# A change to a kernel

A Trainium2 kernel in Tile for eight cores. Each change is traced through the code before it is run; then its result is given, and at the end why.

## The inputs

From the reference program:

~~~python
kernel_name = 'mk_early_fusion_d1_tok_img1024_r4_94a5b7'
~~~

The reference program's inputs, by name, type and shape, before any split over the cores:

~~~text
x: bfloat16 [64, 3, 96, 96]
txt: bfloat16 [64, 77, 256]
L0_tok_W: bfloat16 [256, 768]
L0_tok_b: bfloat16 [256]
L0_tok_cls_token: bfloat16 [1, 1, 256]
L0_tok_pos_enc: bfloat16 [1, 37, 256]
L0_attn_Wq: bfloat16 [256, 256]
L0_attn_bq: bfloat16 [256]
L0_attn_Wk: bfloat16 [256, 256]
L0_attn_bk: bfloat16 [256]
L0_attn_Wv: bfloat16 [256, 256]
L0_attn_bv: bfloat16 [256]
L0_attn_Wo: bfloat16 [256, 256]
L0_attn_bo: bfloat16 [256]
L0_ffn_gate_w: bfloat16 [8, 256]
L0_ffn_w_gate: bfloat16 [8, 128, 256]
L0_ffn_w_up: bfloat16 [8, 128, 256]
L0_ffn_w_down: bfloat16 [8, 256, 128]
~~~

## The kernel

This version passes the check below.

~~~python
from concourse import bass, mybir
from concourse.libnrt import (
    PhysicalAddress,
    get_dma_mask_from_physical,
    logical_to_physical_core_id,
)
BF = mybir.dt.bfloat16
F32 = mybir.dt.float32
ACT = mybir.ActivationFunctionType
OP = mybir.AluOpType
AX = mybir.AxisListType
ENG = mybir.EngineType
NB = 8
T = 114
GB = 4
GT = GB * T
PT = 2 * T
EPS = 1e-5
EVEN = [(0, 114, 0)]
ODD = [(64, 114, 0), (0, 64, 50)]
PIECES = [(0, 2), (2, 2), (4, 1), (5, 1), (6, 1), (7, 1)]
def input_shard_spec():
    cores = ("core_a", "core_b", "hbm")
    return {
        "x": (cores, None, None, None),
        "txt": (cores, None, None),
        "L0_ffn_w_gate": (cores, None, None),
        "L0_ffn_w_up": (cores, None, None),
        "L0_ffn_w_down": (cores, None, None),
    }
def engines(src, dst):
    mask = get_dma_mask_from_physical(src, dst)
    while bin(mask).count("1") > 8:
        mask &= mask - 1
    return mask
def phys_of(arm, rank):
    return logical_to_physical_core_id(
        arm.logical - arm.logical % 8 + rank, arm.node_id_4, trn_type="TRN2"
    )
ORDER = [
    3, 2, 1, 0, 12, 24, 16, 13, 23, 11, 15, 18, 17, 14, 21, 20, 19, 22, 27, 29, 28, 34, 30, 35, 38,
    36, 32, 37, 31, 33, 40, 39, 5, 9, 41, 10, 4, 7, 8, 42, 136, 43, 6, 74, 137, 25, 44, 26, 138,
    139, 45, 46, 47, 141, 51, 75, 59, 48, 57, 76, 142, 140, 49, 60, 50, 145, 55, 143, 58, 79, 198,
    144, 56, 52, 61, 77, 146, 147, 260, 200, 78, 80, 62, 199, 81, 203, 83, 63, 149, 201, 262, 53,
    150, 82, 261, 70, 54, 204, 202, 265, 151, 64, 71, 84, 263, 65, 152, 266, 153, 264, 72, 156, 85,
    73, 154, 66, 207, 157, 269, 67, 267, 155, 158, 87, 86, 205, 68, 206, 159, 88, 162, 69, 89, 161,
    209, 160, 210, 90, 208, 163, 91, 94, 148, 268, 92, 211, 96, 164, 93, 212, 272, 271, 95, 165,
    213, 166, 270, 97, 167, 214, 215, 99, 168, 98, 100, 169, 216, 218, 217, 170, 219, 171, 220, 101,
    273, 221, 180, 172, 102, 274, 222, 173, 181, 275, 174, 178, 103, 175, 182, 104, 179, 176, 276,
    223, 277, 177, 183, 224, 105, 280, 184, 225, 106, 282, 107, 189, 279, 226, 190, 281, 108, 191,
    227, 192, 283, 185, 109, 228, 193, 186, 194, 229, 118, 196, 110, 230, 119, 197, 111, 112, 116,
    120, 113, 363, 231, 121, 285, 114, 117, 115, 122, 187, 232, 123, 364, 188, 195, 124, 284, 233,
    125, 127, 126, 346, 278, 133, 358, 236, 128, 347, 360, 129, 237, 130, 234, 241, 286, 131, 359,
    132, 348, 242, 287, 134, 351, 135, 349, 288, 352, 334, 243, 289, 244, 361, 327, 335, 245, 329,
    235, 246, 240, 290, 238, 322, 328, 247, 239, 291, 339, 323, 248, 330, 341, 340, 292, 249, 251,
    362, 350, 324, 252, 293, 253, 250, 353, 257, 254, 325, 256, 294, 331, 255, 295, 354, 258, 326,
    296, 365, 259, 304, 298, 336, 305, 299, 355, 382, 366, 303, 332, 306, 297, 383, 307, 342, 300,
    302, 367, 308, 337, 375, 377, 309, 343, 333, 376, 387, 310, 338, 378, 389, 301, 388, 384, 311,
    312, 390, 319, 344, 385, 313, 356, 314, 345, 315, 418, 316, 318, 317, 368, 386, 379, 357, 320,
    369, 370, 391, 321, 372, 371, 406, 419, 373, 411, 407, 413, 374, 412, 394, 414, 396, 395, 408,
    397, 399, 409, 401, 400, 415, 398, 380, 410, 402, 392, 381, 403, 420, 404, 393, 421, 416, 405,
    422, 417, 423,
]
ENGINE = {
    31: "ACT", 32: "ACT", 33: "ACT", 35: "ACT", 36: "ACT", 39: "ACT", 45: "ACT", 46: "ACT",
    49: "ACT", 50: "ACT", 56: "DVE", 85: "POOL", 88: "DVE", 132: "DVE", 146: "POOL", 150: "DVE",
    194: "ACT", 208: "POOL", 209: "POOL", 255: "DVE", 256: "ACT", 270: "POOL", 271: "POOL",
    317: "ACT", 318: "DVE", 338: "DVE", 362: "DVE", 374: "DVE", 379: "DVE", 386: "DVE", 398: "DVE",
    403: "DVE", 410: "DVE",
}
class Graph:
    def __init__(self):
        self.ops = []
    def add(self, eng, dur, fn, deps=(), prio=0.0, take=None, give=None, use=None):
        if use is None:
            use = [(t, b) for t in (take, give) if t is not None for b in range(2)]
        deps = tuple(d for d in deps if d is not None)
        self.ops.append((eng, dur, fn, deps, prio, take, give, tuple(use)))
        return len(self.ops) - 1
    def issue(self):
        done, n = set(), len(self.ops)
        for i in ORDER or range(n):
            eng, _, fn, deps, _, _, _, _ = self.ops[i]
            assert done.issuperset(deps)
            done.add(i)
            if fn is None:
                continue
            if isinstance(eng, str):
                fn()
            else:
                fn(ENGINE.get(i, eng[0]))
        assert len(done) == n
def kernel(tc, ins, outs):
    nc = tc.nc
    x, txt = ins["x"], ins["txt"]
    W, bt, cls, pos = (ins["L0_tok_" + n] for n in ("W", "b", "cls_token", "pos_enc"))
    Wq, bq, Wk, bk, Wv, bv, Wo, bo = (
        ins["L0_attn_" + n] for n in ("Wq", "bq", "Wk", "bk", "Wv", "bv", "Wo", "bo")
    )
    gw, wg, wu, wd = (ins["L0_ffn_" + n] for n in ("gate_w", "w_gate", "w_up", "w_down"))
    out = outs[0]
    V, S, P, PE, SP = nc.vector, nc.scalar, nc.gpsimd, nc.tensor, nc.sync
    with (
        tc.sbuf_pool(name="cst", bufs=1) as cp,
        tc.sbuf_pool(name="work", bufs=2) as wp,
        tc.sbuf_pool(name="deep", bufs=4) as dp,
        tc.psum_pool(name="ps", bufs=2) as pp,
        tc.tile_pool(name="scratch", bufs=1, space=bass.MemoryType.DRAM) as rp,
    ):
        tiles = {}
        copy = {"ACT": S.copy, "DVE": V.tensor_copy}
        def bank():
            return pp.tile([128, 512], F32, name="F", bufs=4)
        def bank16():
            return pp.tile([128, 1024], BF, name="F", bufs=4)
        def banks2():
            return pp.tile([128, 2, 512], F32, name="Y", bufs=2)
        h2 = cp.tile([T, NB, 256], F32, name="h2")
        res = [cp.tile([T, c, 256], BF, name=f"res{n}") for n, (_, c) in enumerate(PIECES)]
        G = [cp.tile([T, 8, c, 256], BF, name=f"G{n}") for n, (_, c) in enumerate(PIECES)]
        mine = cp.tile([128, 768], BF, name="mine")
        every = cp.tile([128, 8, 768], BF, name="every")
        xsT = cp.tile([128, 2, NB, T], BF, name="xsT")
        xnat, xT = [], []
        h = cp.tile([T + 1, NB, 256], BF, name="h")
        Wn = [cp.tile([128, 768], BF, name=f"Wn{t}") for t in range(2)]
        for g in range(2):
            xnat.append(cp.tile([72, 16, 6, 16], BF, name=f"xnat{g}"))
            xT.append(cp.tile([128, 3, 2, GB, 64], BF, name=f"xT{g}"))
        def load_x(eng, g):
            eng.dma_start(
                out=xnat[g][:].rearrange("r p n q -> r (p n q)"),
                in_=x[g * GB : (g + 1) * GB]
                .rearrange("b c h w -> (b c h w)")
                .rearrange("(r f) -> r f", f=1536),
            )
        load_x(SP, 0)
        for t in range(2):
            S.dma_start(out=Wn[t][:], in_=W[t * 128 : (t + 1) * 128, :])
        ident = cp.tile([128, 128], BF, name="ident")
        P.memset(ident[:], 0.0)
        P.affine_select(
            out=ident[:], in_=ident[:], compare_op=OP.not_equal, fill=1.0, base=0,
            pattern=[[-1, 128]], channel_multiplier=1,
        )
        for g in range(2):
            P.memset(xT[g][:, :, :, :, 0:1], 0.0)
            P.memset(xT[g][:, :, :, :, 37:64], 0.0)
        pb = cp.tile([97, 256], BF, name="pb")
        V.memset(pb[32:64, :], 0.0)
        V.memset(pb[64:97, :], 0.0)
        P.dma_start(out=pb[0:37, :], in_=pos[0])
        P.dma_start(out=pb[64:65, :], in_=cls[0])
        P.dma_start(out=pb[96:97, :], in_=bt[:].unsqueeze(0))
        he = h[:].rearrange("t (g two) d -> t two g d", two=2)
        te = txt.rearrange("(g two) t d -> two t g d", two=2)
        SP.dma_start(out=he[37:114, 0], in_=te[0])
        SP.dma_start(out=he[0:64, 1], in_=te[1, 13:77])
        SP.dma_start(out=he[101:114, 1], in_=te[1, 0:13])
        load_x(SP, 1)
        zer = cp.tile([128, 512], BF, name="zer")
        V.memset(zer[:], 0.0)
        bk1 = cp.tile([128, 256], BF, name="bk1")
        V.memset(bk1[:], 0.0)
        V.memset(bk1[0:1, :], 1.0)
        bqn = cp.tile([128, 2], BF, name="bqn")
        bvb = cp.tile([T, 256], BF, name="bvb")
        wqn = cp.tile([128, 4, 2, 256], BF, name="wqn")
        def load_w(i, w):
            SP.dma_start(out=wqn[:, i], in_=w.rearrange("(t p) f -> p t f", p=128))
        load_w(1, Wk)
        load_w(2, Wv)
        SP.dma_start(out=bk1[1:2, :], in_=bk[:].unsqueeze(0))
        load_w(0, Wq)
        SP.dma_start(out=bvb[:], in_=bv[:].partition_broadcast(T))
        SP.dma_start(out=bqn[:], in_=bq.rearrange("(j p) -> p j", p=128))
        load_w(3, Wo)
        gwn = cp.tile([8, 256], BF, name="gwn")
        fn = cp.tile([128, 3, 256], BF, name="fn")
        bor = cp.tile([128, 2], BF, name="bor")
        SP.dma_start(out=gwn[:], in_=gw[:])
        SP.dma_start(out=bor[:], in_=bo.rearrange("(j p) -> p j", p=128))
        SP.dma_start(out=fn[:, 0, :], in_=wg[0])
        SP.dma_start(out=fn[:, 1, :], in_=wu[0])
        SP.dma_start(
            out=fn[:, 2, :].rearrange("p (t i) -> p t i", t=2),
            in_=wd[0].rearrange("(t p) i -> p t i", p=128),
        )
        SP.dma_start(out=h[T : T + 1], in_=bo[:].partition_broadcast(NB).unsqueeze(0))
        warm = cp.tile([128, 1], F32, name="warm")
        S.activation(out=warm[:], in_=zer[:, 0:1], func=ACT.Exp)
        sel = cp.tile([97, 2, 64], BF, name="sel")
        P.memset(sel[:], 0.0)
        P.affine_select(
            out=sel[:], in_=sel[:], compare_op=OP.not_equal, fill=1.0, base=0,
            pattern=[[0, 2], [-1, 64]], channel_multiplier=1,
        )
        P.memset(sel[64:65, :, 0:1], 1.0)
        P.memset(sel[96:97, :, 1:37], 1.0)
        ones = cp.tile([128, PT], BF, name="ones")
        V.memset(ones[:], 1.0)
        mhalf = cp.tile([128, 2], F32, name="mhalf")
        V.memset(mhalf[:], -0.5)
        neg1 = cp.tile([128, 1], F32, name="neg1")
        V.memset(neg1[:], -1.0)
        WpT = cp.tile([128, 6, 256], BF, name="WpT")
        wT = cp.tile([128, 2, 3, 256], BF, name="wT")
        woT = cp.tile([128, 2, 272], BF, name="woT")
        def mm(n, cols):
            return n * max(cols, 110) * 0.000525
        def on_act(cols):
            return 0.05 + cols * 0.00084
        def on_dve(cols):
            return 0.07 + cols * 0.00105
        gr = Graph()
        add = gr.add
        def load(t):
            return add("DMA", t, None)
        vxs = [cp.tile([T, 2, 16, 17], BF, name=f"vx{i}") for i in range(4)]
        hm = cp.tile([128, 8], BF, name="hm")
        kvm = cp.tile([128, 2, 8, 17], BF, name="kvm")
        idx = cp.tile([T + 1, T], BF, name="idx")
        iot = cp.tile([128, 8], F32, name="iot")
        def heads():
            P.memset(hm[:], 1.0)
            P.affine_select(
                out=hm[:], in_=hm[:], compare_op=OP.is_ge, fill=0.0, base=0,
                pattern=[[-16, 8]], channel_multiplier=1,
            )
            P.affine_select(
                out=hm[:], in_=hm[:], compare_op=OP.is_ge, fill=0.0, base=15,
                pattern=[[16, 8]], channel_multiplier=-1,
            )
            for j in range(2):
                P.tensor_copy(kvm[:, j], hm[:].unsqueeze(2).to_broadcast([128, 8, 17]))
        def ident_ones():
            P.affine_select(
                out=idx[:], in_=ident[0 : T + 1, 0:T], compare_op=OP.is_ge, fill=1.0, base=T - 1,
                pattern=[[0, T]], channel_multiplier=-1,
            )
        def numbers():
            for e in range(8):
                P.memset(iot[:, e : e + 1], float(e))
        for e, t in (("POOL", 5.15), ("DVE", 1.9), ("ACT", 2.9), ("PE", 0.83)):
            add(e, t, None, [], -99)
        c_vx = [
            add("POOL", 0.14, lambda i=i: P.memset(vxs[i][:, :, :, 16:17], 1.0), [], 20 + i) for i in range(4)
        ]
        c_kvm = add("POOL", 0.9, heads, [], 21)
        c_idx = add("POOL", 0.23, ident_ones, [], 22)
        c_iot = add("POOL", 0.24, numbers, [], 23)
        d_x = [load(2.65), load(6.05)]
        d_w, d_pb = [load(3.3), load(4.35)], load(6.2)
        d_txt = [load(4.2), load(4.7)]
        d_q, d_k, d_v, d_o = load(7.2), load(6.4), load(6.8), load(8.2)
        d_bias, d_g, d_fn = load(7.2), load(8.25), load(10.2)
        bqs = cp.tile([128, 2, 2], F32, name="bqs")
        c_bq = [
            add("POOL", 0.15, lambda: P.tensor_scalar(
                out=bqs[:, 0], in0=bqn[:], scalar1=-1.0, scalar2=0.0, op0=OP.mult, op1=OP.add
            ), [d_bias]),
            add("POOL", 0.15, lambda: P.tensor_scalar(
                out=bqs[:, 1], in0=bqn[:], scalar1=1.0, scalar2=1.0, op0=OP.mult, op1=OP.add
            ), [d_bias]),
        ]
        def warm_up():
            t = bank()
            for i in range(5):
                PE.matmul(t[:], lhsT=zer[:, 0:128], rhs=zer[:], start=True, stop=True)
        o = add("PE", 3.0, warm_up, take=("F", "warm"), prio=-99)
        add("PE", 0.0, None, [o], give=("F", "warm"), prio=-99)
        o_xT = [[], []]
        def x_tokens(g, prio):
            xs = cp.tile([72, 6, 16, 16], BF, name=f"xperm{g}")
            def permute():
                V.tensor_copy(xs[:], xnat[g][:].rearrange("r p n q -> r n p q"))
            def transposes(ph, slot):
                def fn():
                    pt = tiles[slot] = bank16()
                    for nw in range(6):
                        PE.transpose(
                            pt[:, nw * 72 : (nw + 1) * 72],
                            xs[:, nw, ph * 8 : ph * 8 + 8, :].rearrange("r p q -> r (p q)"),
                            ident[0:72, 0:72],
                        )
                return fn
            def evac(ph, c, slot):
                def fn(e):
                    src = tiles[slot][:, 0:432].rearrange(
                        "f (nw b c nh) -> f c b nh nw", nw=6, b=GB, c=3
                    )
                    dst = xT[g][:, c, ph, :, 1:37].rearrange("f b (nh nw) -> f b nh nw", nw=6)
                    copy[e](dst, src[:, c])
                return fn
            a = add("DVE", 0.47, permute, [d_x[g]], prio)
            for ph in range(2):
                slot = ("F", f"x{g}{ph}")
                b = add("PE", 0.4, transposes(ph, slot), [a], prio, take=slot)
                for c in range(3):
                    o_xT[g].append(
                        add(("DVE", "ACT"), (0.215, 0.171), evac(ph, c, slot), [b], prio, give=slot)
                    )
        x_tokens(0, 0)
        o_W = []
        def patch_weights(t):
            slot = ("F", f"W{t}")
            def transposes():
                pt = tiles[slot] = bank16()
                for q in range(6):
                    PE.transpose(
                        pt[:, q * 128 : (q + 1) * 128], Wn[t][:, q * 128 : (q + 1) * 128], ident[:]
                    )
            def evac(e):
                copy[e](
                    WpT[:, :, t * 128 : (t + 1) * 128],
                    tiles[slot][:, 0:768].rearrange("p (q d) -> p q d", q=6),
                )
            a = add("PE", mm(6, 128), transposes, [d_w[t]], 0, take=slot)
            o_W.append(add(("DVE", "ACT"), (0.465, 0.691), evac, [a], 0, give=slot))
        patch_weights(0)
        patch_weights(1)
        x_tokens(1, 6)
        o_wT = {}
        def attn_weights(i, prio, dep, eng):
            slot = ("F", f"wT{i}")
            def transposes():
                pt = tiles[slot] = bank16()
                for k in range(2):
                    for t in range(2):
                        o = (k * 2 + t) * 128
                        PE.transpose(
                            pt[:, o : o + 128], wqn[:, i, t, k * 128 : (k + 1) * 128], ident[:]
                        )
            def evac(e):
                copy[e](
                    wT[:, :, i, :] if i < 3 else woT[:, :, 0:256],
                    tiles[slot][:, 0:512].rearrange("p (k o) -> p k o", k=2),
                )
            a = add("PE", mm(4, 128), transposes, [dep], prio, take=slot)
            o_wT[i] = add(("ACT", "DVE"), (0.478, 0.331), evac, [a], prio, give=slot)
        attn_weights(1, 0, d_k, "ACT")
        attn_weights(2, 0, d_v, "ACT")
        attn_weights(0, 0, d_q, "DVE")
        attn_weights(3, 0, d_o, "ACT")
        gT = cp.tile([128, 2, 16], BF, name="gT")
        cb = cp.tile([128, 8], F32, name="cb")
        gs = cp.tile([8, 6], F32, name="gs")
        gm = cp.tile([8, 2], F32, name="gm")
        gc = cp.tile([8, 256], F32, name="gc")
        gp = cp.tile([8, 512], BF, name="gp")
        bow = cp.tile([128, 2, T], BF, name="bow")
        def split(dst, src, n):
            V.tensor_copy(dst[..., 0:n], src)
            V.tensor_tensor(out=dst[..., n : 2 * n], in0=src, in1=dst[..., 0:n], op=OP.subtract)
        gate_rows = [
            ("POOL", 0.3, lambda: P.tensor_copy(bow[:], bor[:].unsqueeze(2).to_broadcast([128, 2, T]))),
            ("DVE", 0.335, lambda: V.bn_stats(out=gs[:], in_=gwn[:])),
            ("DVE", 0.075, lambda: V.bn_aggr(out=gm[:], in_=gs[:])),
            ("POOL", 0.15, lambda: P.tensor_scalar(
                out=gm[:, 1:2], in0=gm[:, 0:1], scalar1=-1.0, scalar2=0.0, op0=OP.mult, op1=OP.add
            )),
            ("POOL", 0.45, lambda: P.tensor_scalar(
                out=gc[:], in0=gwn[:], scalar1=gm[:, 1:2], scalar2=1.0, op0=OP.add, op1=OP.mult
            )),
            ("POOL", 0.35, lambda: P.tensor_copy(gp[:, 0:256], gc[:])),
            ("POOL", 0.62, lambda: P.tensor_tensor(
                out=gp[:, 256:512], in0=gc[:], in1=gp[:, 0:256], op=OP.subtract
            )),
        ]
        def gate_transposes():
            pt = tiles["gt"] = bank16()
            for hl in range(2):
                for k in range(2):
                    PE.transpose(
                        pt[:, k * 16 + hl * 8 : k * 16 + hl * 8 + 8],
                        gp[:, hl * 256 + k * 128 : hl * 256 + (k + 1) * 128], ident[0:8, 0:8],
                    )
        def gate_copy():
            V.tensor_copy(gT[:], tiles["gt"][:, 0:32].rearrange("p (k e) -> p k e", k=2))
        def gate_products():
            pg = tiles["gg"] = bank()
            for hh in range(2):
                for hl in range(2):
                    for k in range(2):
                        PE.matmul(
                            pg[:, hh * 8 : hh * 8 + 8], lhsT=wqn[:, 3, k, hh * 128 : (hh + 1) * 128],
                            rhs=gT[:, k, hl * 8 : hl * 8 + 8],
                            start=hl == 0 and k == 0, stop=hl == 1 and k == 1,
                        )
            for hl in range(2):
                for k in range(2):
                    PE.matmul(
                        pg[0:T, 16:24], lhsT=bow[:, k, :], rhs=gT[:, k, hl * 8 : hl * 8 + 8],
                        start=hl == 0 and k == 0, stop=hl == 1 and k == 1,
                    )
        def gate_finish():
            pg = tiles["gg"]
            V.tensor_copy(cb[0:T, :], pg[0:T, 16:24])
            split(woT[:, :, 256:272], pg[:, 0:16].rearrange("p (k e) -> p k e", k=2), 8)
        a = None
        for eng, dur, f in gate_rows:
            a = add(eng, dur, f, [d_g, d_bias, a], 12)
        a = add("PE", 0.25, gate_transposes, [a], 0, take=("F", "gt"))
        a = add("DVE", 0.08, gate_copy, [a], 0, give=("F", "gt"))
        a = add("PE", 0.7, gate_products, [a, d_o], 0, take=("F", "gg"))
        o_gate = add("DVE", 0.4, gate_finish, [a, o_wT[3]], 0, give=("F", "gg"))
        def ffn_transposes():
            pt = tiles["fw"] = bank16()
            for i in range(3):
                for k in range(2):
                    PE.transpose(
                        pt[:, (i * 2 + k) * 128 : (i * 2 + k + 1) * 128],
                        fn[:, i, k * 128 : (k + 1) * 128], ident[:],
                    )
        def ffn_weights():
            pt = tiles["fw"]
            S.mul(mine[:, 0:512], pt[:, 0:512], 0.5)
            S.copy(mine[:, 512:768], pt[:, 512:768])
        def gather():
            cc.remote_dma_broadcast_einops(
                every[:], mine[:], remote_sem=cc.sems[len(PIECES)], repeat="R p f -> S p R f"
            )
            cc.wait_inc(cc.sems[len(PIECES)], 16, acquire=[every[:]])
        a = add("PE", 0.5, ffn_transposes, [d_fn], 0, take=("F", "fw"))
        a = add("ACT", 0.75, ffn_weights, [a], 0, give=("F", "fw"))
        a = add("POOL", 0.08, gather, [a])
        d_every = add("DMA", 6.6, None, [a])
        def tile_of(shape, dt, name, p):
            return cp.tile(shape, dt, name=f"{name}{p}")
        o_h = {}
        def embed(p, prio, deps=()):
            g, pr = p // 2, p % 2
            slot = ("F", f"em{p}")
            def fn():
                ph = tiles[slot] = bank()
                for q in range(6):
                    PE.matmul(
                        ph[:, 0:256],
                        lhsT=xT[g][:, q // 2, q % 2, 2 * pr : 2 * pr + 2, :].rearrange("f b n -> f (b n)"),
                        rhs=WpT[:, q, :], start=q == 0, stop=False,
                    )
                PE.matmul(
                    ph[:, 0:256], lhsT=sel[:].rearrange("k b n -> k (b n)"), rhs=pb[:],
                    start=False, stop=True,
                )
            def even(e):
                copy[e](h[0:37, 2 * p], tiles[slot][0:37, 0:256])
            def odd(e):
                copy[e](h[64:101, 2 * p + 1], tiles[slot][64:101, 0:256])
            a = add("PE", mm(7, 256), fn, [*o_xT[g], *o_W, d_pb, *deps], prio, take=slot)
            o_h[2 * p] = add(("ACT", "DVE"), (0.264, 0.331), even, [a, d_txt[0]], prio, give=slot)
            o_h[2 * p + 1] = add(("ACT", "DVE"), (0.264, 0.331), odd, [a, d_txt[1]], prio, give=slot)
        def rstd(mv, name, p, deps, prio):
            rs = tile_of([T, 2], F32, name, p)
            ve = tile_of([T, 2], F32, name + "v", p)
            a = add("POOL", 0.18, lambda: P.tensor_scalar_add(ve[:], mv[:, :, 1], EPS), deps, prio)
            a = add(
                "POOL", 0.67,
                lambda: P.tensor_tensor(out=rs[:], in0=ve[:], in1=mhalf[0:T, :], op=OP.pow), [a], prio,
            )
            return rs, ve, a
        def transpose_pair(name, src, dst, deps, prio):
            slot = ("F", name)
            def transposes():
                pt = tiles[slot] = bank16()
                for k in range(2):
                    for i in range(2):
                        o = (k * 2 + i) * T
                        PE.transpose(pt[:, o : o + T], src[:, i, k * 128 : (k + 1) * 128], ident[0:T, 0:T])
            def evac(e):
                copy[e](dst, tiles[slot][:, 0 : 4 * T].rearrange("p (k i t) -> p k i t", k=2, i=2))
            a = add("PE", 0.3, transposes, deps, prio, take=slot)
            return add(("ACT", "DVE"), (0.431, 0.31), evac, [a], prio, give=slot)
        def moments(mv, p, i, src, deps, prio, give=None, use=None):
            st = tile_of([T, 6], F32, f"st{'ab'[give is not None]}{i}_", p)
            a = add("DVE", 0.335, lambda: V.bn_stats(out=st[:], in_=src()), deps, prio, give=give, use=use)
            return add("DVE", 0.075, lambda: V.bn_aggr(out=mv[:, i, :], in_=st[:]), [a], prio)
        def norm1(p, prio):
            mv = tile_of([T, 2, 2], F32, "mva", p)
            xn = tile_of([T, 2, 256], BF, "xn", p)
            std = tile_of([T, 2], F32, "std", p)
            mn = tile_of([T, 2], F32, "mn", p)
            xnT = tile_of([128, 2, 2, T], BF, "xnT", p)
            ms = [
                moments(mv, p, i, lambda i=i: h[0:T, 2 * p + i, :], [o_h[2 * p + i]], prio) for i in range(2)
            ]
            rs, ve, a = rstd(mv, "rsa", p, ms, prio)
            def shift():
                P.tensor_scalar(
                    out=mn[:], in0=mv[:, :, 0], scalar1=-1.0, scalar2=0.0, op0=OP.mult, op1=OP.add
                )
            def norm(i):
                def fn(e):
                    (V if e == "DVE" else P).tensor_scalar(
                        out=xn[:, i, :], in0=h[0:T, 2 * p + i, :], scalar1=mn[:, i : i + 1],
                        scalar2=rs[:, i : i + 1], op0=OP.add, op1=OP.mult,
                    )
                return fn
            sh = add("POOL", 0.15, shift, ms, prio)
            ns = [add(("DVE", "POOL"), (0.256, 0.527), norm(i), [a, sh], prio) for i in range(2)]
            o_std = add(
                "POOL", 0.15,
                lambda: P.tensor_tensor(out=std[:], in0=ve[:], in1=rs[:], op=OP.mult), [a], prio,
            )
            return xnT, std, transpose_pair(f"xn{p}", xn, xnT[:], ns, prio), o_std
        o_exp = []
        def project(p, prio, xnT, o_xn):
            QT = tile_of([128, 2, PT], BF, "QT", p)
            nq = tile_of([128, 2, PT], F32, "nq", p)
            eq = tile_of([128, 2 * PT], F32, "eq", p)
            ek = tile_of([T, 512], BF, "ek", p)
            kf = tile_of([T, 512], BF, "kf", p)
            sq, sks = ("F", f"q{p}"), (("F", f"k{p}"), ("F", f"v{p}"))
            def queries():
                pq = tiles[sq] = bank()
                for j in range(2):
                    for k in range(2):
                        PE.matmul(
                            pq[:, j * PT : (j + 1) * PT], lhsT=wT[:, k, 0, j * 128 : (j + 1) * 128],
                            rhs=xnT[:, k].rearrange("p b t -> p (b t)"), start=k == 0, stop=k == 1,
                        )
            def relu_q(j):
                def fn():
                    S.activation(
                        out=nq[:, j], in_=tiles[sq][:, j * PT : (j + 1) * PT], func=ACT.Relu,
                        scale=-1.0, bias=bqs[:, 0, j : j + 1],
                    )
                return fn
            def exp_q():
                S.activation(out=eq[:], in_=nq[:].rearrange("p j t -> p (j t)"), func=ACT.Exp, scale=-1.0)
            def phi_q(j):
                def fn():
                    V.scalar_tensor_tensor(
                        out=QT[:, j], in0=tiles[sq][:, j * PT : (j + 1) * PT], scalar=bqs[:, 1, j : j + 1],
                        in1=eq[:, j * PT : (j + 1) * PT], op0=OP.add, op1=OP.max,
                    )
                return fn
            def keys(w):
                def fn():
                    pt = tiles[sks[w]] = bank()
                    for i in range(2):
                        pk = pt[0:T, i * 256 : (i + 1) * 256]
                        for k in range(2):
                            PE.matmul(
                                pk, lhsT=xnT[:, k, i, :], rhs=wT[:, k, 1 + w, :], start=k == 0,
                                stop=w == 1 and k == 1,
                            )
                        if w == 0:
                            PE.matmul(pk, lhsT=ones[:, 0:T], rhs=bk1[:], start=False, stop=True)
                return fn
            def exp_k():
                S.activation(out=ek[:], in_=tiles[sks[0]][0:T, :], func=ACT.Exp, bias=neg1[0:T, :])
            def phi_k():
                V.scalar_tensor_tensor(
                    out=kf[:], in0=ek[:], scalar=1.0, in1=tiles[sks[0]][0:T, :], op0=OP.min, op1=OP.max
                )
            def values():
                V.tensor_tensor(
                    out=vxs[p][:, :, :, 0:16],
                    in0=tiles[sks[1]][0:T, :].rearrange("t (i g d) -> t i g d", i=2, d=16),
                    in1=bvb[:].rearrange("t (g d) -> t g d", d=16).unsqueeze(1).to_broadcast([T, 2, 16, 16]),
                    op=OP.add,
                )
            k0 = add("PE", mm(6, 256), keys(0), [o_xn, o_wT[1], d_bias], prio, take=sks[0])
            k1 = add("PE", mm(4, 256), keys(1), [k0, o_wT[2]], prio, take=sks[1])
            ek_ = add("ACT", 0.571, exp_k, [k0], prio, use=[(sks[0], 0)])
            o_v = add("DVE", 0.602, values, [k1, c_vx[p], d_bias], prio, give=sks[1])
            o_k = add("DVE", 0.602, phi_k, [ek_], prio, give=sks[0])
            q = add("PE", mm(4, 228), queries, [o_xn, o_wT[0], k1], prio, take=sq)
            rq = [add("ACT", 0.331, relu_q(j), [q, *c_bq], prio, use=[(sq, 0)]) for j in range(2)]
            eq_ = add("ACT", 0.471, exp_q, rq, prio)
            o_q = [add("DVE", 0.368, phi_q(j), [eq_, *c_bq], prio, give=sq) for j in range(2)]
            o_exp.extend((eq_, ek_))
            return QT, kf, o_q, o_k, o_v, k1
        def attend(p, prio, QT, kf, o_q, o_k, o_v, _):
            vx = vxs[p]
            kv = tile_of([128, 2, 272], BF, "kv", p)
            z = tile_of([T, 2, 16], F32, "z", p)
            ao = tile_of([T, 2, 256], BF, "ao", p)
            aT = tile_of([128, 2, 2, T], BF, "aT", p)
            s1, s2 = ("Y", f"kv{p}"), ("Y", f"at{p}")
            def outer():
                pkv = tiles[s1] = banks2()
                for i in range(2):
                    for j in range(2):
                        PE.matmul(
                            pkv[:, i, j * 136 : (j + 1) * 136], lhsT=kf[:, i * 256 + j * 128 : i * 256 + (j + 1) * 128],
                            rhs=vx[:, i, j * 8 : (j + 1) * 8, :].rearrange("t g d -> t (g d)"),
                            start=True, stop=True,
                        )
            def mask():
                V.tensor_tensor(
                    out=kv[:], in0=tiles[s1][:, :, 0:272],
                    in1=kvm[:].rearrange("p j g d -> p (j g d)").unsqueeze(1).to_broadcast([128, 2, 272]),
                    op=OP.mult,
                )
            def apply():
                po = tiles[s2] = banks2()
                for i in range(2):
                    for j in range(2):
                        PE.matmul(
                            po[0:T, i, j * 136 : (j + 1) * 136], lhsT=QT[:, j, i * T : (i + 1) * T],
                            rhs=kv[:, i, j * 136 : (j + 1) * 136], start=True, stop=True,
                        )
            def pov():
                return tiles[s2][0:T, :, 0:272].rearrange("t i (g d) -> t i g d", d=17)
            def z_add():
                V.tensor_scalar_add(z[:], pov()[:, :, :, 16], 1e-6)
            def z_inv():
                V.reciprocal(z[:], z[:])
            def scale():
                V.tensor_tensor(
                    out=ao[:].rearrange("t i (g d) -> t i g d", d=16), in0=pov()[:, :, :, 0:16],
                    in1=z[:].unsqueeze(3).to_broadcast([T, 2, 16, 16]), op=OP.mult,
                )
            a = add("PE", mm(4, 136), outer, [o_k, o_v], prio, take=s1)
            a = add("DVE", 0.635, mask, [a, c_kvm], prio, give=s1)
            a = add("PE", mm(4, 136), apply, [a, *o_q], prio, take=s2)
            a = add("DVE", 0.098, z_add, [a], prio, use=[(s2, 0), (s2, 1)])
            a = add("DVE", 0.269, z_inv, [a], prio)
            a = add("DVE", 0.602, scale, [a], prio, give=s2)
            return aT, transpose_pair(f"ao{p}", ao, aT[:], [a], prio)
        o_xs, o_nm, o_ffn, masks, o_res = {}, {}, {}, {}, []
        def route(p, prio, aT, o_aT, xnT, std, o_std):
            b0 = 2 * p
            sl = ("Y", f"wo{p}")
            mv = tile_of([T, 2, 2], F32, "mvb", p)
            xs = tile_of([T, 2, 256], BF, "xs", p)
            l2 = tile_of([T, 2, 16], F32, "l2", p)
            lg, lt = (tile_of([T, 2, 8], F32, n, p) for n in ("lg", "lt"))
            hot = tile_of([T, 2, 8], BF, "hot", p)
            hotT = rp.tile([2 * 8 * T], BF, name=f"hotT{p}")
            mx, ix, rw, mr, mq = (tile_of([T, 2], F32, n, p) for n in ("mx", "ix", "rw", "mr", "mq"))
            sh, sh2 = [T, 2, 8], [T, 2, 16]
            def out_proj(i):
                def fn():
                    if i == 0:
                        tiles[sl] = banks2()
                    pw = tiles[sl]
                    PE.matmul(
                        pw[0:T, i, 0:272], lhsT=aT[:, 0, i, :], rhs=woT[:, 0, :], start=True, stop=False
                    )
                    PE.matmul(pw[0:T, i, 0:256], lhsT=idx[:], rhs=h[:, b0 + i, :], start=False, stop=False)
                    PE.matmul(
                        pw[0:T, i, 0:272], lhsT=aT[:, 1, i, :], rhs=woT[:, 1, :], start=False, stop=True
                    )
                    for k in range(2):
                        PE.matmul(
                            pw[0:T, i, 272:288], lhsT=xnT[:, k, i, :], rhs=gT[:, k, :],
                            start=k == 0, stop=k == 1,
                        )
                return fn
            def keep(i):
                return lambda e: copy[e](h2[:, b0 + i, :], tiles[sl][0:T, i, 0:256])
            def logits1():
                V.tensor_tensor(
                    out=l2[:], in0=tiles[sl][0:T, :, 272:288],
                    in1=std[:].unsqueeze(2).to_broadcast(sh2), op=OP.mult,
                )
            def logits2():
                V.tensor_tensor(out=l2[:], in0=tiles[sl][0:T, :, 256:272], in1=l2[:], op=OP.add)
            def bc(t):
                return t[:].unsqueeze(2).to_broadcast(sh)
            iob = iot[0:T].unsqueeze(1).to_broadcast(sh)
            chain = [
                lambda E: E.tensor_tensor(out=lg[:], in0=l2[:, :, 0:8], in1=l2[:, :, 8:16], op=OP.add),
                lambda E: E.tensor_tensor(
                    out=lg[:], in0=lg[:], in1=cb[0:T].unsqueeze(1).to_broadcast(sh), op=OP.add
                ),
                lambda E: E.tensor_reduce(out=mx[:], in_=lg[:], axis=AX.X, op=OP.max),
                lambda E: E.tensor_tensor(out=lt[:], in0=lg[:], in1=bc(mx), op=OP.is_lt),
                lambda E: E.scalar_tensor_tensor(
                    out=lt[:], in0=lt[:], scalar=8.0, in1=iob, op0=OP.mult, op1=OP.add
                ),
                lambda E: E.tensor_reduce(out=ix[:], in_=lt[:], axis=AX.X, op=OP.min),
                lambda E: E.tensor_tensor(out=hot[:], in0=iob, in1=bc(ix), op=OP.is_equal),
            ]
            def on(f):
                return lambda e: f(P if e == "POOL" else V)
            w = [add("PE", 0.55, out_proj(0), [o_aT, o_gate, c_idx], prio, take=sl, use=[(sl, 0)])]
            w.append(add("PE", 0.55, out_proj(1), [w[0]], prio, use=[(sl, 1)]))
            ms = [
                moments(
                    mv, p, i, lambda i=i: tiles[sl][0:T, i, 0:256], [w[1]], prio, give=sl, use=[(sl, i)]
                )
                for i in range(2)
            ]
            rs, _, o_rs = rstd(mv, "rsb", p, ms, prio)
            keeps = [add(("ACT", "DVE"), (0.264, 0.331), keep(i), [ms[i]], prio, give=sl, use=[(sl, i)]) for i in range(2)]
            a = add("DVE", 0.1, logits1, [w[1], o_std, c_iot], prio, use=[(sl, 0), (sl, 1)])
            a = add("DVE", 0.1, logits2, [a], prio, give=sl)
            o_mx = None
            for n, f in enumerate(chain):
                if n in (2, 5):
                    a = add("DVE", 0.09, lambda f=f: f(V), [a], prio)
                else:
                    a = add(("DVE", "POOL"), (0.09, 0.15), on(f), [a], prio)
                if n == 2:
                    o_mx = a
            b = add(
                ("DVE", "POOL"), (0.07, 0.13),
                on(lambda E: E.tensor_tensor(out=mq[:], in0=mx[:], in1=rs[:], op=OP.mult)),
                [o_mx, o_rs], prio,
            )
            b = add("ACT", 0.1, lambda: S.activation(out=rw[:], in_=mq[:], func=ACT.Tanh, scale=0.5), [b], prio)
            b = add(
                "DVE", 0.07,
                lambda: V.scalar_tensor_tensor(
                    out=rw[:], in0=rw[:], scalar=1.0, in1=rs[:], op0=OP.add, op1=OP.mult
                ), [b], prio,
            )
            c = add(
                ("DVE", "POOL"), (0.07, 0.13),
                on(lambda E: E.scalar_tensor_tensor(
                    out=mr[:], in0=mv[:, :, 0], scalar=-1.0, in1=rw[:], op0=OP.mult, op1=OP.mult
                )), [b], prio,
            )
            def scaled(i):
                def fn(e):
                    if e == "ACT":
                        S.activation(
                            out=xs[:, i, :], in_=h2[:, b0 + i, :], func=ACT.Identity,
                            scale=rw[:, i : i + 1], bias=mr[:, i : i + 1],
                        )
                    else:
                        (V if e == "DVE" else P).tensor_scalar(
                            out=xs[:, i, :], in0=h2[:, b0 + i, :], scalar1=rw[:, i : i + 1],
                            scalar2=mr[:, i : i + 1], op0=OP.mult, op1=OP.add,
                        )
                return fn
            x0, x1 = (
                add(("POOL", "ACT", "DVE"), (0.527, 0.493, 0.323), scaled(i), [c, keeps[i]], prio)
                for i in range(2)
            )
            masks[p] = cp.tile([128, 2, 8, T], BF, name=f"mask{p}")
            def spread():
                SP.dma_start(out=hotT[:].rearrange("(i e t) -> t i e", i=2, e=8), in_=hot[:])
                SP.dma_start(
                    out=masks[p][:].rearrange("p i e t -> p (i e t)"), in_=hotT[:].partition_broadcast(128)
                )
            o_nm[p] = add("DMA", (7.0, 7.0, 8.3, 8.0)[p], spread, [a], prio)
            o_xs[p] = transpose_pair(f"xs{p}", xs, xsT[:, :, b0 : b0 + 2, :], [x0, x1], prio)
        def ffn(b, prio):
            p = b // 2
            xv = [xsT[:, k, b, :] for k in range(2)]
            act = tile_of([128, 8, T], BF, "act", b)
            sgs = [tile_of([128, 4 * T], BF, f"sg{i}_", b) for i in range(2)]
            o_act = []
            def experts(e0, prio):
                sg_, su = ("F", f"g{b}{e0}"), ("F", f"u{b}{e0}")
                sg = sgs[e0 // 4]
                def gate():
                    pg = tiles[sg_] = bank()
                    for i in range(4):
                        o = pg[:, i * T : (i + 1) * T]
                        for k in range(2):
                            PE.matmul(
                                o, lhsT=every[:, e0 + i, k * 128 : (k + 1) * 128], rhs=xv[k],
                                start=k == 0, stop=k == 1,
                            )
                def up():
                    pu = tiles[su] = bank()
                    for i in range(4):
                        for k in range(2):
                            PE.matmul(
                                pu[:, i * T : (i + 1) * T],
                                lhsT=every[:, e0 + i, 256 + k * 128 : 256 + (k + 1) * 128], rhs=xv[k],
                                start=k == 0, stop=k == 1,
                            )
                def silu():
                    S.activation(out=sg[:], in_=tiles[sg_][:, 0 : 4 * T], func=ACT.Silu)
                def prod():
                    V.tensor_tensor(
                        out=act[:, e0 : e0 + 4, :].rearrange("p e t -> p (e t)"),
                        in0=tiles[su][:, 0 : 4 * T], in1=sg[:], op=OP.mult,
                    )
                def select(e):
                    v = act[:, e0 : e0 + 4, :]
                    (V if e == "DVE" else P).tensor_tensor(
                        out=v, in0=v, in1=masks[p][:, b % 2, e0 : e0 + 4, :], op=OP.mult
                    )
                a = add("PE", mm(8, 114), gate, [d_every, o_xs[p]], prio, take=sg_)
                s_ = add("ACT", on_act(456), silu, [a, *o_exp], prio, give=sg_)
                u = add("PE", mm(8, 114), up, [a], prio, take=su)
                u = add("DVE", on_dve(456), prod, [s_, u], prio, give=su)
                o_act.append(add(("POOL", "DVE"), (1.0, 0.31), select, [u, o_nm[p]], prio))
            for e0 in range(0, 8, 4):
                experts(e0, prio)
            sl = ("Y", f"y{b}")
            def down():
                tiles[sl] = banks2()
                for e in range(8):
                    PE.matmul(
                        tiles[sl][0:T, 0, 0:256], lhsT=act[:, e, :], rhs=every[:, e, 512:768],
                        start=e == 0, stop=e == 7,
                    )
            def finish():
                n = next(n for n, (first, count) in enumerate(PIECES) if first <= b < first + count)
                first, count = PIECES[n]
                V.tensor_add(res[n][:, b - first, :], tiles[sl][0:T, 0, 0:256], h2[:, b, :])
            o_ffn[b] = add("PE", mm(8, 256), down, [*o_act, o_ffn[b - 1] if b else None], prio, take=sl)
            o_res.append(add("DVE", 0.335, finish, [o_ffn[b]], prio, give=sl))
        def transmit(n):
            def fn():
                send(cc, n)
            return fn
        def own(n):
            first, count = PIECES[n]
            for b in range(first, first + count):
                for s0, s1, d0 in (EVEN, ODD)[b % 2]:
                    P.dma_start(out=out[b, d0 : d0 + s1 - s0], in_=res[n][s0:s1, b - first, :])
        def send(cc, n):
            for arm in tc.SwitchCoreId([ENG.Pool], n=256):
                rank = arm.logical % 8
                if rank == 0:
                    if n < 4:
                        own(n)
                    continue
                dst = phys_of(arm, 0)
                pa = PhysicalAddress.from_phys(dst)
                mask = engines(arm.pa.phys, dst)
                cc.remote_dma(
                    G[n][:, rank], res[n][:],
                    remote_sem=cc.sems[n], pid=pa.pnc, routing_id=pa.rid, dma_engine_mask=mask,
                    local_sem=cc.sems[len(PIECES) + 1],
                )
                cc.wait_inc(
                    cc.sems[len(PIECES) + 1], bin(mask).count("1"), acquire_for_writing=[res[n][:]],
                    block_collective=n == len(PIECES) - 1,
                )
        def receive(cc):
            ov = out.rearrange("(r b) t d -> b t r d", r=8)
            for arm in tc.SwitchCoreId([ENG.Pool, ENG.SP], n=256):
                if arm.logical % 8:
                    continue
                total = sum(
                    bin(engines(phys_of(arm, r), arm.pa.phys)).count("1")
                    for r in range(1, 8)
                )
                for n, (p, cnt) in enumerate(PIECES):
                    if n >= 4:
                        own(n)
                    cc.wait_inc(
                        cc.sems[n], total, acquire=[G[n][:, r] for r in range(1, 8)]
                    )
                    for b in range(p, p + cnt):
                        for s0, s1, d0 in (EVEN, ODD)[b % 2]:
                            SP.dma_start(out=ov[b, d0 : d0 + s1 - s0, 1:8], in_=G[n][s0:s1, 1:8, b - p, :])
        with tc.collective(
            replica_groups=[list(range(8))], shared_outs=[*(g[:] for g in G), every[:]], sems=len(PIECES) + 2
        ) as cc:
            o_keys = []
            for p in range(4):
                embed(p, 0 * p)
                xnT, std, o_xn, o_std = norm1(p, 0 * p)
                feats = project(p, 0 * p, xnT, o_xn)
                o_keys.append(feats[-1])
                aT, o_aT = attend(p, 0 * p, *feats)
                route(p, 0 * p, aT, o_aT, xnT, std, o_std)
            for b in range(NB):
                ffn(b, 6)
            for n, (first, count) in enumerate(PIECES):
                add("POOL", (1.7, 1.35, 0.75, 0.95, 0.25, 0.25)[n], transmit(n), [o_res[first + count - 1]], 6)
            with tc.manual_schedule(engines={ENG.PE, ENG.Activation, ENG.DVE, ENG.Pool}):
                gr.issue()
            receive(cc)
~~~

## The check

Each version is built for the chip and then run in the instruction-level simulator with its race detector on. The run must end, and the outputs must be finite and agree with the reference within bounds. A version can fail by a data race, a semaphore race, a deadlock, NaN or inf, wrong values, a read of memory that it has not written, or a refusal by the build. The simulator fills memory that was never written with NaN and refuses most reads of bytes that still belong to an earlier tile. Tile gives a tile its slot at its first write; tiles of one tag take their slots in the order in which the code first writes them, while other ready work may be reordered; a deadlock over slots is found when the kernel is built.

## Change 1, to the kernel above

~~~diff
--- before.py
+++ after.py
@@ -38,35 +38,37 @@
         arm.logical - arm.logical % 8 + rank, arm.node_id_4, trn_type="TRN2"
     )
 ORDER = [
-    3, 2, 1, 0, 12, 24, 16, 13, 23, 11, 15, 18, 17, 14, 21, 20, 19, 22, 27, 29, 28, 34, 30, 35, 38,
-    36, 32, 37, 31, 33, 40, 39, 5, 9, 41, 10, 4, 7, 8, 42, 136, 43, 6, 74, 137, 25, 44, 26, 138,
-    139, 45, 46, 47, 141, 51, 75, 59, 48, 57, 76, 142, 140, 49, 60, 50, 145, 55, 143, 58, 79, 198,
-    144, 56, 52, 61, 77, 146, 147, 260, 200, 78, 80, 62, 199, 81, 203, 83, 63, 149, 201, 262, 53,
-    150, 82, 261, 70, 54, 204, 202, 265, 151, 64, 71, 84, 263, 65, 152, 266, 153, 264, 72, 156, 85,
-    73, 154, 66, 207, 157, 269, 67, 267, 155, 158, 87, 86, 205, 68, 206, 159, 88, 162, 69, 89, 161,
-    209, 160, 210, 90, 208, 163, 91, 94, 148, 268, 92, 211, 96, 164, 93, 212, 272, 271, 95, 165,
-    213, 166, 270, 97, 167, 214, 215, 99, 168, 98, 100, 169, 216, 218, 217, 170, 219, 171, 220, 101,
-    273, 221, 180, 172, 102, 274, 222, 173, 181, 275, 174, 178, 103, 175, 182, 104, 179, 176, 276,
-    223, 277, 177, 183, 224, 105, 280, 184, 225, 106, 282, 107, 189, 279, 226, 190, 281, 108, 191,
-    227, 192, 283, 185, 109, 228, 193, 186, 194, 229, 118, 196, 110, 230, 119, 197, 111, 112, 116,
-    120, 113, 363, 231, 121, 285, 114, 117, 115, 122, 187, 232, 123, 364, 188, 195, 124, 284, 233,
-    125, 127, 126, 346, 278, 133, 358, 236, 128, 347, 360, 129, 237, 130, 234, 241, 286, 131, 359,
-    132, 348, 242, 287, 134, 351, 135, 349, 288, 352, 334, 243, 289, 244, 361, 327, 335, 245, 329,
-    235, 246, 240, 290, 238, 322, 328, 247, 239, 291, 339, 323, 248, 330, 341, 340, 292, 249, 251,
-    362, 350, 324, 252, 293, 253, 250, 353, 257, 254, 325, 256, 294, 331, 255, 295, 354, 258, 326,
-    296, 365, 259, 304, 298, 336, 305, 299, 355, 382, 366, 303, 332, 306, 297, 383, 307, 342, 300,
-    302, 367, 308, 337, 375, 377, 309, 343, 333, 376, 387, 310, 338, 378, 389, 301, 388, 384, 311,
-    312, 390, 319, 344, 385, 313, 356, 314, 345, 315, 418, 316, 318, 317, 368, 386, 379, 357, 320,
-    369, 370, 391, 321, 372, 371, 406, 419, 373, 411, 407, 413, 374, 412, 394, 414, 396, 395, 408,
-    397, 399, 409, 401, 400, 415, 398, 380, 410, 402, 392, 381, 403, 420, 404, 393, 421, 416, 405,
+    3, 2, 1, 0, 18, 15, 21, 19, 12, 22, 24, 14, 20, 23, 17, 16, 11, 13, 27, 29, 28, 30, 34, 31, 38,
+    33, 37, 32, 36, 40, 35, 39, 10, 41, 4, 6, 8, 42, 136, 5, 9, 43, 7, 74, 137, 25, 46, 26, 138,
+    139, 44, 45, 51, 141, 75, 47, 140, 59, 53, 76, 142, 52, 143, 50, 79, 48, 145, 57, 144, 49, 55,
+    77, 58, 198, 80, 78, 147, 146, 56, 60, 81, 54, 149, 148, 199, 83, 260, 61, 82, 150, 201, 200,
+    84, 151, 202, 203, 261, 262, 86, 263, 62, 152, 85, 265, 153, 204, 156, 63, 264, 154, 87, 207,
+    205, 157, 155, 206, 158, 70, 88, 159, 162, 209, 208, 89, 71, 163, 210, 64, 90, 161, 72, 91, 65,
+    73, 160, 94, 92, 211, 95, 164, 93, 212, 66, 96, 67, 165, 266, 68, 166, 267, 97, 269, 213, 167,
+    268, 69, 168, 270, 215, 99, 100, 214, 98, 271, 169, 217, 272, 218, 101, 170, 220, 171, 219, 216,
+    273, 221, 180, 102, 172, 274, 174, 222, 275, 173, 175, 181, 103, 176, 223, 179, 182, 276, 178,
+    104, 183, 177, 277, 184, 105, 224, 280, 185, 225, 189, 106, 190, 281, 191, 107, 278, 226, 282,
+    192, 108, 227, 186, 194, 193, 228, 109, 187, 229, 283, 188, 195, 196, 118, 110, 197, 230, 285,
+    231, 351, 111, 119, 112, 116, 120, 353, 284, 121, 352, 122, 232, 113, 123, 279, 114, 233, 115,
+    124, 346, 125, 242, 234, 127, 363, 117, 126, 354, 133, 128, 347, 365, 129, 364, 243, 286, 130,
+    235, 236, 131, 348, 132, 366, 358, 244, 240, 245, 287, 134, 359, 360, 135, 288, 246, 237, 349,
+    339, 241, 238, 239, 334, 289, 350, 340, 327, 290, 335, 251, 361, 367, 322, 252, 328, 253, 341,
+    291, 323, 362, 329, 254, 342, 255, 292, 324, 330, 293, 256, 336, 325, 247, 258, 331, 294, 248,
+    337, 259, 295, 249, 326, 338, 382, 250, 296, 257, 387, 298, 383, 304, 389, 299, 305, 388, 297,
+    306, 375, 343, 300, 303, 301, 307, 390, 377, 376, 332, 308, 302, 309, 378, 310, 344, 313, 333,
+    314, 315, 311, 316, 355, 312, 317, 319, 384, 345, 318, 356, 385, 418, 368, 357, 320, 369, 370,
+    321, 372, 419, 371, 399, 373, 394, 400, 386, 391, 401, 395, 379, 396, 402, 411, 374, 397, 413,
+    412, 406, 414, 380, 407, 403, 398, 408, 415, 392, 381, 409, 420, 404, 410, 393, 421, 416, 405,
     422, 417, 423,
 ]
 ENGINE = {
-    31: "ACT", 32: "ACT", 33: "ACT", 35: "ACT", 36: "ACT", 39: "ACT", 45: "ACT", 46: "ACT",
-    49: "ACT", 50: "ACT", 56: "DVE", 85: "POOL", 88: "DVE", 132: "DVE", 146: "POOL", 150: "DVE",
-    194: "ACT", 208: "POOL", 209: "POOL", 255: "DVE", 256: "ACT", 270: "POOL", 271: "POOL",
-    317: "ACT", 318: "DVE", 338: "DVE", 362: "DVE", 374: "DVE", 379: "DVE", 386: "DVE", 398: "DVE",
-    403: "DVE", 410: "DVE",
+    31: "ACT", 33: "ACT", 37: "ACT", 39: "ACT", 44: "ACT", 45: "ACT", 48: "ACT", 49: "ACT",
+    50: "ACT", 52: "DVE", 54: "DVE", 84: "POOL", 85: "POOL", 88: "DVE", 120: "POOL", 121: "POOL",
+    126: "POOL", 127: "POOL", 132: "ACT", 135: "DVE", 147: "POOL", 182: "POOL", 183: "POOL",
+    185: "POOL", 188: "POOL", 189: "POOL", 194: "ACT", 200: "DVE", 209: "POOL", 244: "POOL",
+    245: "POOL", 247: "POOL", 251: "POOL", 255: "ACT", 270: "POOL", 271: "POOL", 302: "DVE",
+    309: "POOL", 312: "POOL", 317: "ACT", 318: "ACT", 321: "DVE", 326: "DVE", 343: "DVE",
+    350: "DVE", 355: "DVE", 379: "DVE", 386: "DVE", 403: "DVE", 410: "DVE", 415: "DVE",
 }
 class Graph:
     def __init__(self):
@@ -691,7 +693,7 @@
             a = add("DVE", 0.1, logits2, [a], prio, give=sl)
             o_mx = None
             for n, f in enumerate(chain):
-                if n in (2, 5):
+                if n in (2, 4, 5):
                     a = add("DVE", 0.09, lambda f=f: f(V), [a], prio)
                 else:
                     a = add(("DVE", "POOL"), (0.09, 0.15), on(f), [a], prio)
@@ -710,10 +712,10 @@
                 ), [b], prio,
             )
             c = add(
-                ("DVE", "POOL"), (0.07, 0.13),
-                on(lambda E: E.scalar_tensor_tensor(
+                "DVE", 0.07,
+                lambda: V.scalar_tensor_tensor(
                     out=mr[:], in0=mv[:, :, 0], scalar=-1.0, in1=rw[:], op0=OP.mult, op1=OP.mult
-                )), [b], prio,
+                ), [b], prio,
             )
             def scaled(i):
                 def fn(e):
~~~

### Trace

1. Hunks in order. Hunk one replaces `ORDER`, the sequence in which `issue` calls the closures; it touches the turn-taking of PSUM tags "F" (`bufs=4`) and "Y" (`bufs=2`), and every engine queue. It also replaces `ENGINE`, which picks the engine where a node offers a tuple. Hunk two puts chain step 4 with 2 and 5, always on `V`. Hunk three makes the `mr` node plain "DVE" with a direct lambda.

2. Numbering is needed first. The four fillers are 0-3, `c_vx` 4-7, `c_kvm` 8, `c_idx` 9, `c_iot` 10, loads 11-24, `c_bq` 25-26, warm-up 27-28. `x_tokens(0)` is 29-37, patch weights 38-41, `x_tokens(1)` 42-50, attention weights 51-58, gate 59-69, ffn weights 70-71, gather 72, `d_every` 73. Each pair p takes 62 nodes from 74+62p: embed +0..2, norm +3..14, project +15..25, attend +26..33, route +34..61. Each ffn takes 12 from 322+12b; transmits are 418-423. The total is 424. Hunks two and three change no node count, so the indices stay the same.

3. Is each `ENGINE` entry one of its node's choices? 31, 33, 37, 44, 45, 48-50 are x evacuations (DVE or ACT). 39 is a W evacuation, 52 and 54 attention-weight evacuations. 84, 85, 147, 209, 270, 271 are `norm` on POOL. 120, 121, 182, 183, 244, 245 are chain steps 0 and 1; 185, 247, 309 step 3; 126, 188, 312 step 6; 127, 189, 251 the `mq` product. 132, 194, 255, 317, 318 are `scaled` on ACT. 88, 135 and 321 are pair evacuations, 200 an odd embed copy, 302 a `keep`. 326, 343, 350, 355, 379, 386, 403, 410 and 415 are selects on DVE. No entry names a forbidden choice, and none names 124 or 130 or their siblings.

4. Does any node now on POOL touch PSUM? Step 0 reads `l2[:, :, 0:8]` and `l2[:, :, 8:16]`; `l2` comes from `tile_of`, hence from `cp`, SBUF. Step 1 reads `lg` and `cb`, step 3 `lg` and `mx`, step 6 `iot` and `ix`, and `mq` reads `mx` and `rs`. All are SBUF. `logits1` and `logits2`, which read `tiles[sl]`, stay "DVE". The Trainium skill's PSUM page bars GpSimd from PSUM altogether, and nothing here breaks that.

5. Are those operations legal on Pool? They are plain `tensor_tensor` with add, is_lt, is_equal and mult in float32, `hot` in bf16 holding 0 or 1. The scalar-tensor-tensor forms, step 4 and `mr`, are now bound to `V`. The kernel already issues `P.tensor_tensor` with `OP.pow`, subtract and mult. For is_lt and is_equal on Pool the Trainium skill does not say; the residual doubt remains open, though no printed line contradicts it. Values are the same: `iot` holds 0..7, `lt*8+iot` is exact, and the compare with `ix` is exact.

6. Hunk three: `add("DVE", 0.07, lambda: ..., [b], prio)`; since `isinstance(eng, str)`, `fn()` is called without argument and the lambda takes none. `mv[:, :, 0]` and `rw` are both [T, 2]. In the chain, `lambda f=f: f(V)` binds the loop variable. Both close.

7. Does `assert done.issuperset(deps)` hold? First stretch: 27, 29, 28, 30, 34, 31, 38 follow their loads 11 and 13, listed among the first eighteen. 136 (embed 1) needs 31-33, 35-37, 39, 41, 15: 35, 39, 41 are just before it. 198 needs 44-46 and 48-50; 49 precedes 55, which precedes 198. Middle: 205 follows 207, but needs only 202 and 204, both earlier. 170 needs 169, 69, 9; all present. 351 needs 197 and 73; 352 needs all exponents, the last being 283 and 277, issued earlier. 251 needs 246 and 239, both before it. Late: 332 needs 326 and 331; 356 needs 350, 355, 344; 380 needs 374, 379, 368; 398 needs 397, which stands just before 413. 423 follows 417. Walking the whole list found each number once, so the length assertion holds as well.

8. Can the "F" ring be overrun, a fifth tile being opened while four still await readers? Start: 30, 34, 38 give three live; 31, 33, 32 free the first, then 40 makes three; by 41 none is live. Around 53 the live tiles are those of 74, 51, 47, 53: four; 76 frees one before 57. At 214 live are 94, 213, 168, 214: four; 98 frees one before 218. At 106 live are 275, 276, 280, 106: four; 107 and 278 free two. At 353 live are 275 (awaiting 279), 280 (awaiting 284), 351, 353: four; 284 follows immediately and 352 next, so 346 finds room. Late: 411 and 413, then 413 and 406, make two. The count never exceeds four.

9. And "Y", with two? 170 (wo1) then 102 (at0): two; wo1's last reader 178 and at0's 105 precede 224. 226 with 108: two; 229 frees one before 232, giving wo0 and wo2. 286 needs wo0 closed: readers 110, 112, 116, 117, 118, 119 all precede it, 117 the last. 288 follows 287, which frees kv3, so wo2 and at3 are two. 294 opens alone; 332 joins it; 302 closes wo3 before 344. 356 follows 333 and 345; 368 makes two; 380 comes after 357 and 369. Since each take has a free slot in one serial order, and each engine queue is a subsequence of that order, no slot cycle forms.

10. The gather at 72 now precedes 65 on Pool, where before it followed 65. Could `cc.wait_inc(cc.sems[len(PIECES)], 16, ...)` hold Pool while a peer needs something behind it? The broadcast reads `mine`, written by 71 on ACT, whose predecessors (70, 24 and earlier queue items) do not use 65 or later Pool work. Every core sends before it waits, so each send happens; 65, 66 and 69 merely come later. Transmits 418-423 keep their relative order, and the counts in `receive` are untouched.

11. Undeclared accesses: `gT` (67) and the `woT` tail (69) precede 108 through `o_gate`; `cb` read in 121 likewise. `std` of each pair (86, 148, 210, 272) precedes its `logits1`. `hot` from Pool goes to the SP DMA inside `spread`, after the node in ORDER, so Tile sees write then read. Bank sharing between DVE and ACT readers of one slot, as 302 on DVE beside 303 on ACT, is ordered by Tile per bank. No first read comes ahead of its write.

12. Weighing: the order is a legal serial schedule with slot counts at or below their limits, and operands stay in legal memories. The riskiest new access is Pool's comparison in step 3 and step 6; memory is closed by `lg`, `mx`, `iot`, `ix` being `cp` tiles, and the operation's legality on Pool is the remaining doubt. The forecast is that the version will pass.

Verdict before the run: it passes the check (chance of passing: 88 in 100).

### Result

The version was refused by the build.

~~~text
AssertionError: tensor_tensor on nc.gpsimd: is_lt with in0 dt.float32, in1 dt.float32 and out dt.float32 has no Pool-engine datapath: with a floating-point out the Pool engine runs only pow, or add, subtract and mult on floating-point inputs (neuron-cc: NCC_IBIR766 "the Pool engine only supports pow/add/subtract/mult for float TensorTensor", or NCC_IXCG966 / NCC_IXCG083 when in0 is a 32- or 64-bit integer); use nc.vector.tensor_tensor
~~~

## Trying a fix

The build refuses a `tensor_tensor` with `is_lt` on `nc.gpsimd` with float32 inputs and output: for a floating-point output, a `tensor_tensor` on Pool runs only pow, or add, subtract and mult on floating-point inputs. The operation is chain step 3, `lt` from `lg` and `mx`. Route starts at 108+62p and its chain at 120+62p, so step 3 is 123, 185, 247, 309; the new `ENGINE` sends 185, 247 and 309 to "POOL". The same slip stands at step 6, `is_equal` from `iob` and `ix` into bf16 `hot`: entries 126, 188 and 312. Trace step 5 left this as a doubt. A repair must keep both `tensor_tensor` comparisons off Pool. The chain's engine choice covers every pair at once, whereas deleting entries would leave "POOL" an offered choice. The adds of steps 0 and 1 and the `mq` product remain legal there.

~~~diff
--- before.py
+++ after.py
@@ -694,5 +694,5 @@
             o_mx = None
             for n, f in enumerate(chain):
-                if n in (2, 4, 5):
+                if n > 1:
                     a = add("DVE", 0.09, lambda f=f: f(V), [a], prio)
                 else:
~~~

Steps 2 to 6 become plain "DVE" nodes, whose closure calls `f(V)`; `issue` then ignores the six `ENGINE` entries. Node count, `ORDER` and dependencies stay the same, and these nodes touch only SBUF tiles, so the "F" and "Y" counts are unchanged. Pool keeps adds in this chain, and the `mq` product beside it. The remaining risk is a fault of the new order that the refusal hid, such as a slot cycle or a race; a recount of the early "F" tiles found none, so a pass is likely. Chance of passing: 88 in 100.

The patched version passed the check.

The pass confirms that keeping steps 3 and 6 off Pool clears the refusal, and that no fault that the check can find hid behind it; the patched version was not run on a chip. The patch cures the fault. It gives up the change's Pool placement of both comparisons. Entries 126, 185, 188, 247, 309 and 312 of `ENGINE` are now unread and could go. That step 6 alone would be refused was not tested.

## Why change 1 failed

The message's list of permitted Pool operators decides the case. In the first kernel both comparisons already had "POOL" among their choices, but no chain node stood in `ENGINE`, so `issue` fell back to `eng[0]`, which is "DVE". The tuple was never a proof that Pool could run every operator in the chain.

On a chip. The build refuses this version, so no program exists and nothing reaches a chip.

The trace in hindsight. Step 5 went wrong. It reached the exact place and wrote that "the residual doubt remains open", yet step 12 still forecast a pass. It leaned on `P.tensor_tensor` with "`OP.pow`, subtract and mult", which shows those operators legal and says nothing of comparisons.

The printed code gave a sign. Every `P.tensor_tensor` that really ran in the passing kernel used pow, subtract or mult. The six new "POOL" entries for steps 3 and 6 were therefore the first `tensor_tensor` comparisons on Pool. The patched version takes them off again and keeps the adds and the `mq` products there.

Step 8 has a small slip: after 284 comes 121, then 352, so 352 is not next; the slot count is unaffected. Step 11 gives 302 beside 303 as an example of bank sharing, but `keep(i)` reads `tiles[sl][0:T, i, 0:256]`, so the two nodes read different banks and need no order between them. Step 10 closed on each core sending before it waits. The stronger reason is that this `cc.wait_inc`, without `block_collective`, holds no engine.

To carry over. When an engine table moves elementwise work to Pool, list each moved operator with its input and output dtypes: a `tensor_tensor` with floating-point output must be pow, or add, subtract or mult on floating-point inputs there, so `tensor_tensor` compares such as is_lt and is_equal with a floating-point output must stay on the vector engine.
